# A change to a kernel

A Trainium2 kernel in Tile for eight cores. Each change is traced through the code before it is run; then its result is given, and at the end why.

## The inputs

From the reference program:

~~~python
kernel_name = 'mk_flamingo_gated_d1_seqx_r4_2bcc33'
~~~

The reference program's inputs, by name, type and shape, before any split over the cores:

~~~text
x: bfloat16 [8, 256, 512]
ctx_2048: bfloat16 [8, 256, 512]
mask_Bx1x2048_fk1: bfloat16 [8, 1, 512]
g_xattn: bfloat16 [1]
g_ffn: bfloat16 [1]
L0_xattn_Wq: bfloat16 [256, 256]
L0_xattn_bq: bfloat16 [256]
L0_xattn_Wk: bfloat16 [256, 256]
L0_xattn_bk: bfloat16 [256]
L0_xattn_Wv: bfloat16 [256, 256]
L0_xattn_bv: bfloat16 [256]
L0_ffn_Wr: bfloat16 [32, 512]
L0_ffn_U: bfloat16 [32, 512, 16]
L0_ffn_V: bfloat16 [32, 16, 512]
L0_ffn_attr: bfloat16 [32, 32]
L0_ffn_Wa: bfloat16 [1, 32]
~~~

## The kernel

This version passes the check below.

~~~python
from concourse import bass, mybir
from concourse.libnrt import PhysicalAddress
from concourse.masks import make_identity
from concourse.replica_groups import get_dma_mask_from_physical
import concourse.tile as tile
F32 = mybir.dt.float32
BF16 = mybir.dt.bfloat16
ALU = mybir.AluOpType
ACTF = mybir.ActivationFunctionType
ET = mybir.EngineType
AX = mybir.AxisListType
R8 = ("core_a", "core_b", "hbm")
T = 512
EPS = 1e-5
LIM_K, LIM_Q = 450.0, 200.0
def input_shard_spec():
    return {
        "x": (R8, None, None),
        "ctx_2048": (R8, None, None),
        "mask_Bx1x2048_fk1": (R8, None, None),
    }
def logical_to_phys(logical, node):
    for k in range(128):
        pa = PhysicalAddress.from_phys(k, node_id=node)
        if pa.to_logical() == logical:
            return pa
    raise AssertionError(logical)
def kernel(tc: tile.TileContext, ins: dict, outs: list) -> None:
    nc = tc.nc
    x_d, c_d, m_d = ins["x"], ins["ctx_2048"], ins["mask_Bx1x2048_fk1"]
    out = outs[0]
    V, G, S, P = nc.vector, nc.gpsimd, nc.scalar, nc.tensor
    FG = [(0, 128), (128, 64), (192, 64)]
    with (
        tc.sbuf_pool(name="const", bufs=1) as cp,
        tc.sbuf_pool(name="work", bufs=2) as wp,
        tc.sbuf_pool(name="epool", bufs=6) as ep,
        tc.psum_pool(name="ps_s", bufs=3) as ps_s,
        tc.psum_pool(name="ps_acc", bufs=1) as ps_acc,
        tc.psum_pool(name="ps_w", bufs=1) as ps_w,
    ):
        x_sb = cp.tile([128, 2, T], BF16, name="x_sb")
        ctx_sb = cp.tile([128, 2, T], BF16, name="ctx_sb")
        w_sb = cp.tile([128, 3, 2, 256], BF16, name="w_sb")
        nc.sync.dma_start(out=x_sb[:, 0], in_=x_d[0, 0:128, :])
        S.dma_start(out=x_sb[:, 1], in_=x_d[0, 128:256, :])
        nc.sync.dma_start(out=w_sb[:, 0], in_=ins["L0_xattn_Wk"].rearrange("(a p) c -> p a c", p=128))
        S.dma_start(out=w_sb[:, 1], in_=ins["L0_xattn_Wq"].rearrange("(a p) c -> p a c", p=128))
        nc.sync.dma_start(out=ctx_sb[:], in_=c_d[0].rearrange("(a p) t -> p a t", p=128))
        S.preload_act_table_set("natural_log_exp_and_others")
        nc.sync.dma_start(out=w_sb[:, 2], in_=ins["L0_xattn_Wv"].rearrange("(a p) c -> p a c", p=128))
        ident = cp.tile([128, 128], BF16, name="ident")
        ones = cp.tile([128, 128], BF16, name="ones")
        bpad = cp.tile([1, 2, 16, 32], BF16, name="bpad")
        wT = cp.tile([128, 2, 2, 16, 32], BF16, name="wT")
        V.memset(bpad[:], 0.0)
        V.memset(ones[:], 1.0)
        V.memset(bpad[:, 0, :, 16:17], 1.0)
        V.memset(bpad[:, 1, :, 17:18], 999424.0)
        V.memset(wT[:], 0.0)
        eps_t = cp.tile([128, 1], F32, name="eps_t")
        V.memset(eps_t[:], EPS)
        ones_t = cp.tile([128, 128], BF16, name="ones_t")
        V.memset(ones_t[:], 1.0 / T)
        bones = cp.tile([128, 4], BF16, name="bones")
        lim = cp.tile([128, 2], F32, name="lim")
        V.memset(lim[:, 0:1], LIM_K)
        V.memset(lim[:, 1:2], LIM_Q)
        mhalf = cp.tile([128, 1], F32, name="mhalf")
        V.memset(mhalf[:], -0.5)
        bvb = cp.tile([128, 256], BF16, name="bvb")
        msk = cp.tile([128, 4], BF16, name="msk")
        gg = cp.tile([128, 2], BF16, name="gg")
        for bi, nm in enumerate(("L0_xattn_bk", "L0_xattn_bq")):
            G.dma_start(out=bpad[:, bi, :, 0:16], in_=ins[nm].rearrange("(o h d) -> o h d", o=1, d=16))
        G.affine_select(ident[:], ones[:], [[-1, 128]], ALU.is_equal, 0.0, base=0, channel_multiplier=1)
        G.dma_start(out=msk[:], in_=m_d[0, 0].rearrange("(p c) -> p c", c=4))
        G.dma_start(out=bvb[:], in_=ins["L0_xattn_bv"].rearrange("(o c) -> o c", o=1).broadcast_to([128, 256]))
        G.dma_start(out=gg[:, 0:1], in_=ins["g_xattn"].rearrange("(o c) -> o c", o=1).broadcast_to([128, 1]))
        G.dma_start(out=gg[:, 1:2], in_=ins["g_ffn"].rearrange("(o c) -> o c", o=1).broadcast_to([128, 1]))
        wr_sb = cp.tile([32, T], BF16, name="wr_sb")
        nc.sync.dma_start(out=wr_sb[:], in_=ins["L0_ffn_Wr"][:, :])
        attr_sb = cp.tile([32, 32], BF16, name="attr_sb")
        nc.sync.dma_start(out=attr_sb[:], in_=ins["L0_ffn_attr"][:, :])
        wa_sb = cp.tile([32, 1], BF16, name="wa_sb")
        nc.sync.dma_start(out=wa_sb[:], in_=ins["L0_ffn_Wa"].rearrange("o a -> a o"))
        xg = []
        for g, (lo, n) in enumerate(FG[0:1]):
            xt = cp.tile([n, T], BF16, name=f"xg{g}")
            nc.sync.dma_start(out=xt[:], in_=x_d[0, lo : lo + n, :])
            xg.append(xt)
        u_sb = cp.tile([128, 32, 64], BF16, name="u_sb")
        nc.sync.dma_start(out=u_sb[:], in_=ins["L0_ffn_U"].rearrange("s (p c) r -> p s (c r)", c=4))
        v_sb = cp.tile([128, 4, T], BF16, name="v_sb")
        for qq in range(4):
            nc.sync.dma_start(
                out=v_sb[32 * qq : 32 * qq + 32],
                in_=ins["L0_ffn_V"].rearrange("s (m q) h -> q s m h", q=4)[qq],
            )
        st = cp.tile([128, 2, V.BN_STATS_DIM], F32, name="st")
        mv = cp.tile([128, 2, 2], F32, name="mv")
        xn = cp.tile([128, 2, T], BF16, name="xn")
        rstd = cp.tile([128, 2], F32, name="rstd")
        wvT = cp.tile([128, 2, 256], BF16, name="wvT")
        bias = cp.tile([128, 8], F32, name="bias")
        kT = cp.tile([128, 4, T], BF16, name="kT")
        qT = cp.tile([128, 4, T], BF16, name="qT")
        vaug = cp.tile([128, 4, 16, 17], BF16, name="vaug")
        def w_half(wi, o, pool, tag, eng):
            pt = pool.tile([128, 2, 128], BF16, name="pt", tag=tag)
            for a in range(2):
                P.transpose(pt[:, a], w_sb[:, wi, o, a * 128 : (a + 1) * 128], ident[:])
            eng(wT[:, wi, :, 8 * o : 8 * o + 8, 0:16], pt[:].rearrange("p a (h d) -> p a h d", d=16))
        def project(i, which, pool, tag, act=False):
            src = ctx_sb if which == 0 else xn
            dst = kT if which == 0 else qT
            pp = pool.tile([128, T], F32, name="pp", tag=tag)
            for a in range(2):
                P.matmul(
                    pp[:],
                    wT[:, which, a].rearrange("p h d -> p (h d)")[:, i * 128 : (i + 1) * 128],
                    src[:, a],
                    start=a == 0,
                    stop=a == 1,
                )
            kq[i, which] = pp
            if act is not None:
                evac_kq(i, which, act)
        kq = {}
        sqk = {}
        okc, okn = {}, {}
        def square(i, which, eng):
            t = cp.tile([128, T], BF16, name=f"sqk{which}{i}")
            src = (kT if which == 0 else qT)[:, i]
            eng.tensor_tensor(t[:], src, src, ALU.mult)
            sqk[i, which] = t
        def check_norms(i0):
            ch = ps_w.tile([128, 2, 2, 4, 4], F32, name="ch", tag="w")
            for w in range(2):
                for i in range(2):
                    for c in range(4):
                        P.matmul(
                            ch[:, w, i, c], sqk[i0 + i, w][:, c * 128 : (c + 1) * 128], bones[:], start=True, stop=True
                        )
            mx = cp.tile([128, 2], F32, name=f"mx{i0}")
            V.tensor_reduce(mx[:], ch[:].rearrange("p w i c j -> p w (i c j)"), AX.X, ALU.max)
            okc[i0] = cp.tile([128, 2], BF16, name=f"okc{i0}")
            V.tensor_tensor(okc[i0][:], mx[:], lim[:], ALU.is_le)
        def count_ok(i0):
            cn = ps_w.tile([1, 1], F32, name="cn", tag="w")
            for w in range(2):
                P.matmul(cn[:], okc[i0][:, w : w + 1], ones[:, 0:1], start=w == 0, stop=w == 1)
            okn[i0] = cp.tile([1, 1], mybir.dt.int32, name=f"okn{i0}")
            V.tensor_copy(okn[i0][:], cn[:])
        def evac_kq(i, which, act):
            pp = kq.pop((i, which))
            dst = kT if which == 0 else qT
            o = dst[:, i].rearrange("k (c p) -> k c p", c=4)
            r = pp[:].rearrange("k (p c) -> k c p", c=4)
            b = bias[:, 4 * which + i : 4 * which + i + 1]
            if act == "split":
                S.activation(o[:, 0:2], r[:, 0:2], ACTF.Identity, bias=b)
                V.tensor_scalar(o[:, 2:4], r[:, 2:4], b, None, ALU.add)
            elif act:
                S.activation(o, r, ACTF.Identity, bias=b)
            else:
                V.tensor_scalar(o, r, b, None, ALU.add)
        def v_weights(pool, tag):
            pt = pool.tile([128, 2, 256], BF16, name="ptv", tag=tag)
            for a in range(2):
                for o in range(2):
                    P.transpose(pt[:, a, o * 128 : (o + 1) * 128], w_sb[:, 2, o, a * 128 : (a + 1) * 128], ident[:])
            V.tensor_copy(wvT[:], pt[:])
        bvm = cp.tile([128, 4, 256], BF16, name="bvm")
        def project_v():
            pp = ps_s.tile([128, 4, 256], F32, name="ppv", tag="sp")
            for c in range(4):
                for a in range(2):
                    P.matmul(
                        pp[:, c],
                        ctx_sb[:, a].rearrange("k (p c) -> k c p", c=4)[:, c],
                        wvT[:, a],
                        start=a == 0,
                        stop=a == 1,
                    )
            return pp
        def evac_v(pp):
            for c in range(4):
                V.scalar_tensor_tensor(
                    vaug[:, c, :, 0:16],
                    pp[:, c].rearrange("p (h d) -> p h d", d=16),
                    msk[:, c : c + 1],
                    bvm[:, c].rearrange("p (h d) -> p h d", d=16),
                    ALU.mult,
                    ALU.add,
                )
        tg = cp.tile([128, 2], F32, name="tg")
        tmg = cp.tile([128, 4], F32, name="tmg")
        def gates():
            V.tensor_scalar(tg[:], tg[:], 1.0, None, ALU.add)
            V.reciprocal(tg[:], tg[:])
            V.tensor_scalar(tg[:], tg[:], -2.0, 1.0, ALU.mult, ALU.add)
            V.tensor_scalar(tmg[:], msk[:], tg[:, 0:1], None, ALU.mult)
        xc = cp.tile([128, 2, T], BF16, name="xc")
        xcT = cp.tile([128, 4, 256], BF16, name="xcT")
        wrT = cp.tile([128, 4, 32], BF16, name="wrT")
        aw = cp.tile([128, 32], F32, name="aw")
        def prep_x():
            pt = ps_w.tile([128, 2, 4, 128], BF16, name="ptx", tag="w")
            for a in range(2):
                for c in range(4):
                    P.transpose(pt[:, a, c], xc[:, a].rearrange("k (p c) -> k c p", c=4)[:, c], ident[:])
            for a in range(2):
                V.tensor_copy(xcT[:, :, a * 128 : (a + 1) * 128], pt[:, a])
        def prep_router():
            pt = ps_w.tile([128, 5, 32], BF16, name="ptr", tag="w")
            for c in range(4):
                P.transpose(pt[:, c], wr_sb[:].rearrange("k (p c) -> k c p", c=4)[:, c], ident[0:32, 0:32])
            P.transpose(pt[0:32, 4], attr_sb[:], ident[0:32, 0:32])
            V.tensor_copy(wrT[:], pt[:, 0:4])
            atT = cp.tile([32, 32], BF16, name="atT")
            V.tensor_copy(atT[:], pt[0:32, 4])
            war = cp.tile([32, 128], BF16, name="war")
            V.tensor_copy(war[:], wa_sb[:].broadcast_to([32, 128]))
            pz = ps_w.tile([128, 32], F32, name="pz", tag="w")
            P.matmul(pz[:], war[:], atT[:], start=True, stop=True)
            awl = cp.tile([128, 32], F32, name="awl")
            V.tensor_copy(awl[:], pz[:])
            S.activation(aw[:], awl[:], ACTF.Exp, scale=-1.0)
        def router_gate():
            V.tensor_scalar(aw[:], aw[:], 1.0, None, ALU.add)
            V.reciprocal(aw[:], aw[:])
        uc = cp.tile([128, 4, T], BF16, name="uc")
        def prep_u(c):
            V.tensor_copy(
                uc[:, c].rearrange("p (r s) -> p r s", r=16),
                u_sb[:, :, c * 16 : (c + 1) * 16].rearrange("p s r -> p r s"),
            )
        at_t = [cp.tile([128, 4, n], BF16, name=f"at{g}") for g, (lo, n) in enumerate(FG)]
        x2_t = [cp.tile([128, 4, n], BF16, name=f"x2_{g}") for g, (lo, n) in enumerate(FG)]
        xz_t = [cp.tile([128, 4, n], BF16, name=f"xz{g}") for g, (lo, n) in enumerate(FG)]
        sq_t = [cp.tile([128, 4, n], BF16, name=f"sq{g}") for g, (lo, n) in enumerate(FG)]
        GRP = [(0, 0), (0, 64), (1, 0), (2, 0)]
        lands = [cp.tile([n, 8, T], BF16, name=f"land{g}") for g, (lo, n) in enumerate(FG)]
        with tc.collective(
            replica_groups=[list(range(8))], shared_outs=[l[:] for l in lands], sems=3
        ) as cc:
            es = {}
            accs = {}
            def burst(n, hold=False, pre=0):
                i, c = divmod(n, 4)
                held = None
                for pair in range(2):
                    sp = ps_s.tile([128, 2, T], F32, name="sp", tag="sp")
                    if pair == 0:
                        for _ in range(pre):
                            P.matmul(sp[:, 0], ident[:], x_sb[:, 0], start=True, stop=True)
                    for jj in range(2):
                        j = pair * 2 + jj
                        P.matmul(
                            sp[:, jj],
                            kT[32 * j : 32 * j + 32, i, c * 128 : (c + 1) * 128],
                            qT[32 * j : 32 * j + 32, i, :],
                            start=True,
                            stop=True,
                        )
                    e = ep.tile([128, 2, T], BF16, name="e")
                    es[n, pair] = e
                    def act(e=e, sp=sp):
                        S.activation(e[:], sp[:], ACTF.Exp, scale=0.25)
                    if hold and pair == 1:
                        held = act
                    else:
                        act()
                return held
            def pv(n, pair, e=None, acc=None):
                i, c = divmod(n, 4)
                first = c == 0 and pair == 0
                if acc is None:
                    if first:
                        accs[i] = ps_acc.tile([128, T], F32, name="acc", tag="acc")
                    acc = accs[i]
                    e = es.pop((n, pair))
                av = acc[:, 0:272].rearrange("p (c h e) -> p c h e", c=4, h=4)
                for jj in range(2):
                    j = pair * 2 + jj
                    for tcn in range(4):
                        P.matmul(
                            av[:, tcn, j],
                            e[:, jj, tcn * 128 : (tcn + 1) * 128],
                            vaug[:, c, 4 * i + j],
                            start=first and jj == 0 and tcn == 0,
                            stop=pair == 1 and c == 3 and jj == 1 and tcn == 3,
                            skip_group_check=True,
                        )
            def normalise(i, last):
                g, off = GRP[i]
                av = accs[i][:, 0:272].rearrange("p (c h e) -> p c h e", c=4, h=4)
                at, x2 = (t[:, :, off : off + 64] for t in (at_t[g], x2_t[g]))
                r = wp.tile([128, 4, 4], F32, name="r")
                V.tensor_scalar(r[:], av[:, :, :, 16], 1e-36, None, ALU.max)
                V.reciprocal(r[:], r[:])
                V.tensor_tensor(r[:], r[:], tmg[:].unsqueeze(2).broadcast_to([128, 4, 4]), ALU.mult)
                V.tensor_tensor(
                    at.rearrange("p c (h d) -> p c h d", d=16),
                    av[:, :, :, 0:16],
                    r[:].unsqueeze(3).broadcast_to([128, 4, 4, 16]),
                    ALU.mult,
                )
                E = V if i >= 2 else G
                E.tensor_tensor(x2, at, xcT[:, :, 64 * i : 64 * i + 64], ALU.add)
            def exact_max(i0, acc):
                mrow = cp.tile([1, 2, T], BF16, name=f"mrow{i0}")
                for i in range(2):
                    nc.sync.dma_start(
                        out=mrow[:, i].rearrange("o (c p) -> o c p", c=4),
                        in_=m_d[0].rearrange("o (p c) -> o c p", c=4),
                    )
                V.tensor_scalar(mrow[:], mrow[:], 1.0, None, ALU.subtract)
                for j in range(4):
                    nc.sync.dma_start(out=kT[32 * j + 17 : 32 * j + 18, i0 : i0 + 2], in_=mrow[:])
                nm = cp.tile([128, 4, 8], BF16, name=f"nm{i0}")
                mxr = cp.tile([128, 1], F32, name=f"mxr{i0}")
                for h in range(8):
                    i, j = i0 + h // 4, h % 4
                    for c in range(4):
                        sp = ps_w.tile([128, T], F32, name="spm", tag="w")
                        P.matmul(
                            sp[:],
                            qT[32 * j : 32 * j + 32, i, c * 128 : (c + 1) * 128],
                            kT[32 * j : 32 * j + 32, i, :],
                            start=True,
                            stop=True,
                        )
                        V.tensor_reduce(mxr[:], sp[:], AX.X, ALU.max)
                        V.tensor_scalar(nm[:, c, h : h + 1], mxr[:], -1.0, None, ALU.mult)
                nt = ps_w.tile([8, 4, 128], BF16, name="nt", tag="w")
                for c in range(4):
                    P.transpose(nt[:, c], nm[:, c], ident[:])
                nms = cp.tile([8, T], BF16, name=f"nms{i0}")
                V.tensor_copy(nms[:], nt[:].rearrange("h c p -> h (c p)"))
                for h in range(8):
                    i, j = i0 + h // 4, h % 4
                    nc.sync.dma_start(out=qT[32 * j + 16 : 32 * j + 17, i], in_=nms[h : h + 1, :])
                for n in range(4 * i0, max(es)[0] + 1):
                    i, c = divmod(n, 4)
                    for pair in range(2):
                        pending = (n, pair) in es
                        e = es[n, pair] if pending else ep.tile([128, 2, T], BF16, name="e")
                        for jj in range(2):
                            j = pair * 2 + jj
                            sp = ps_w.tile([128, T], F32, name="spr", tag="w")
                            P.matmul(
                                sp[:],
                                kT[32 * j : 32 * j + 32, i, c * 128 : (c + 1) * 128],
                                qT[32 * j : 32 * j + 32, i, :],
                                start=True,
                                stop=True,
                            )
                            S.activation(e[:, jj], sp[:], ACTF.Exp, scale=0.25)
                        if not pending:
                            pv(n, pair, e=e, acc=acc)
            def guard(i0):
                engines = [ET.PE, ET.DVE, ET.Activation, ET.SP]
                ok = nc.values_load(okn[i0][:], engines=engines, min_val=0, max_val=256)
                with tc.If(ok < 256, preferred_fallthrough_block=False):
                    exact_max(i0, accs[i0])
            def ffn(g):
                lo, n = FG[g]
                last = g == 2
                at, x2, xz, sq = at_t[g], x2_t[g], xz_t[g], sq_t[g]
                def bank(shape, nm):
                    if last:
                        return ps_s.tile(shape, F32, name=nm, tag="sp")
                    return ps_w.tile(shape, F32, name=nm, tag="w")
                def attn_back(dst, start):
                    for c in range(4):
                        P.matmul(
                            dst.rearrange("k (p c) -> k c p", c=4)[:, c], at[:, c], ident[:], start=start and c == 0,
                            stop=not start and c == 3, skip_group_check=True,
                        )
                if last:
                    stt = bank([128, T], "stt")[:]
                    hub = bank([128, T], "hub")[:]
                else:
                    stt = hub = bank([128, T], "stt")[:]
                mean, sc, ss = stt[:, 0:n], stt[0:n, 128:160], stt[0:n, 160:161]
                if n == 64:
                    hu = hub[:, 192:448].rearrange("k (m t) -> k m t", m=4)
                for c in range(4):
                    P.matmul(mean, ones_t[:], at[:, c], start=c == 0, stop=c == 3)
                V.tensor_tensor(xz[:], x2[:], mean.unsqueeze(1).broadcast_to([128, 4, n]), ALU.subtract)
                V.tensor_tensor(sq[:], xz[:], xz[:], ALU.mult)
                if not last:
                    yield
                for c in range(4):
                    P.matmul(sc, xz[:, c], wrT[:, c], start=c == 0, stop=c == 3)
                for c in range(4):
                    P.matmul(ss, sq[:, c], ones_t[:, 0:1], start=c == 0, stop=c == 3)
                if n == 128:
                    scs = wp.tile([n, 33], F32, name=f"scs{g}")
                    V.tensor_copy(scs[:], stt[0:n, 128:161])
                    sc, ss = scs[:, 0:32], scs[:, 32:33]
                def hidden(hu, ms=range(4)):
                    for m in ms:
                        for c in range(4):
                            P.matmul(
                                hu[:, m],
                                uc[:, c, m * 128 : (m + 1) * 128],
                                xz[:, c],
                                start=c == 0,
                                stop=c == 3,
                            )
                if last:
                    hidden(hu)
                rs = wp.tile([n, 1], F32, name=f"rs{g}")
                if last:
                    S.activation(rs[:], ss, ACTF.Ln, bias=eps_t[0:n])
                    S.activation(rs[:], rs[:], ACTF.Exp, scale=-0.5)
                else:
                    var = wp.tile([n, 1], F32, name=f"var{g}")
                    V.tensor_scalar(var[:], ss, EPS, None, ALU.add)
                    G.tensor_tensor(rs[:], var[:], mhalf[0:n], ALU.pow)
                m8 = wp.tile([n, 8], F32, name=f"m8{g}")
                V.max(m8[:], sc)
                d = wp.tile([n, 32], F32, name=f"d{g}")
                V.tensor_scalar(d[:], sc, m8[:, 0:1], None, ALU.subtract)
                if not last:
                    yield
                p = wp.tile([n, 32], F32, name=f"p{g}")
                z = wp.tile([n, 1], F32, name=f"z{g}")
                S.activation(p[:], d[:], ACTF.Exp, scale=rs[:], accum_out=z[:])
                hus = wp.tile([128, 4, n], BF16, name=f"hus{g}")
                if g == 1:
                    yield
                if not last:
                    if n == 128:
                        hu = bank([128, 4, n], "hu")[:]
                    hidden(hu)
                V.tensor_copy(hus[:], hu)
                if last:
                    gx = hub[:, 448 : 448 + n]
                    xa = ps_acc.tile([n, T], F32, name="xa", tag="acc")[:]
                    P.matmul(xa, ident[:, 64:128], x_sb[:, 1], start=True, stop=False, skip_group_check=True)
                    attn_back(xa, False)
                    xs = wp.tile([n, T], F32, name=f"xs{g}")
                    S.copy(xs[:], xa)
                elif g == 0:
                    yield
                mp = wp.tile([n, 4, 32], BF16, name=f"mp{g}")
                s2 = wp.tile([n, 1], F32, name=f"s2{g}")
                ga = wp.tile([n, 1], F32, name=f"ga{g}")
                junk = wp.tile([n, 32], F32, name=f"junk{g}")
                hg = wp.tile([128, 4, n], BF16, name=f"hg{g}")
                V.scalar_tensor_tensor(
                    mp[:],
                    sc.unsqueeze(1).broadcast_to([n, 4, 32]),
                    m8[:, 1:2],
                    p[:].unsqueeze(1).broadcast_to([n, 4, 32]),
                    ALU.is_ge,
                    ALU.mult,
                    accum_out=s2[:],
                )
                def expand(src):
                    P.matmul(gx, src[:].rearrange("k q s -> k (q s)"), ident[0:n, 0:n], start=True, stop=True)
                    V.tensor_tensor(hg[:], gx.unsqueeze(1).broadcast_to([128, 4, n]), hus[:], ALU.mult)
                if last:
                    expand(mp)
                V.scalar_tensor_tensor(junk[:], mp[:, 0], 4.0, aw[0:n], ALU.mult, ALU.mult, accum_out=ga[:])
                rr = wp.tile([n, 1], F32, name=f"rr{g}")
                co = wp.tile([n, 1], F32, name=f"co{g}")
                rt = wp.tile([n, 1], F32, name=f"rt{g}")
                V.scalar_tensor_tensor(rr[:], z[:], 4e-8, s2[:], ALU.mult, ALU.add)
                V.tensor_tensor(rt[:], rs[:], tg[0:n, 1:2], ALU.mult)
                V.reciprocal(rr[:], rr[:])
                V.tensor_tensor(rt[:], rt[:], rr[:], ALU.mult)
                V.scalar_tensor_tensor(co[:], ga[:], 0.8, rr[:], ALU.mult, ALU.mult)
                V.scalar_tensor_tensor(co[:], co[:], 3.6, rt[:], ALU.add, ALU.mult)
                if not last:
                    mpc = wp.tile([n, 4, 32], BF16, name=f"mpc{g}")
                    V.tensor_scalar(mpc[:], mp[:], co[:], None, ALU.mult)
                    yield
                    gx = bank([128, n], "gx")[:]
                    expand(mpc)
                    yield
                y = bank([n, T], "y")
                yo = wp.tile([n, T], BF16, name=f"yo{g}")
                if g == 1:
                    P.matmul(y[:], ident[:, 0:64], x_sb[:, 1], start=True, stop=False, skip_group_check=True)
                    attn_back(y[:], False)
                    yield
                elif g == 0:
                    attn_back(y[:], True)
                for m in range(4):
                    P.matmul(y[:], hg[:, m], v_sb[:, m], start=last and m == 0, stop=m == 3, skip_group_check=True)
                if last:
                    V.scalar_tensor_tensor(yo[:], y[:], co[:], xs[:], ALU.mult, ALU.add)
                elif g == 1:
                    S.copy(yo[:], y[:])
                else:
                    V.tensor_tensor(yo[:], y[:], xg[g][:], ALU.add)
                send(g, yo)
            def send(g, yo):
                lo, n = FG[g]
                sem = cc.sems[g]
                for arm in tc.SwitchCoreId([ET.Pool, ET.SP], n=128):
                    base = arm.logical - arm.logical % 8
                    rank = arm.logical % 8
                    pas = [logical_to_phys(base + r, arm.node_id_4) for r in range(8)]
                    masks = [get_dma_mask_from_physical(pa.phys, pas[0].phys) for pa in pas]
                    if rank:
                        cc.remote_dma(
                            lands[g][:, rank],
                            yo[:],
                            remote_sem=sem,
                            pid=pas[0].pnc,
                            routing_id=pas[0].rid,
                            dma_engine_mask=masks[rank],
                        )
                    else:
                        if g == 0:
                            cc.wait_entry_barrier(synchronizes=[l[:] for l in lands])
                        nc.sync.dma_start(out=out[0, lo : lo + n, :], in_=yo[:])
                        cc.wait_inc(sem, sum(bin(m).count("1") for m in masks[1:]), acquire=[lands[g][:]])
                        nc.sync.dma_start(
                            out=out[1:8, lo : lo + n, :].rearrange("b t h -> t b h"), in_=lands[g][:, 1:8]
                        )
            with tc.manual_schedule(engines={ET.PE, ET.DVE, ET.Activation}):
                warm = ps_w.tile([128, T], F32, name="warm", tag="w")
                def warm_up(k):
                    for _ in range(k):
                        P.matmul(warm[:, 0:128], ones[:], ones[:], start=True, stop=True)
                warm_up(26)
                V.bn_stats(st[:, 0], x_sb[:, 0])
                V.bn_stats(st[:, 1], x_sb[:, 1])
                for a in range(2):
                    V.bn_aggr(mv[:, a], st[:, a : a + 1])
                S.activation(rstd[:], mv[:, :, 1], ACTF.Ln, bias=eps_t[:])
                S.activation(rstd[:], rstd[:], ACTF.Exp, scale=-0.5)
                w_half(0, 0, ps_s, "sp", V.tensor_copy)
                w_half(1, 0, ps_s, "sp", S.copy)
                warm_up(4)
                for a in range(2):
                    V.tensor_scalar(xn[:, a], x_sb[:, a], mv[:, a, 0:1], rstd[:, a : a + 1], ALU.subtract, ALU.mult)
                project(0, 0, ps_s, "sp", act=None)
                warm_up(2)
                bps = ps_acc.tile([128, 8], F32, name="bps", tag="acc")
                for n in range(8):
                    P.matmul(
                        bps[:, n : n + 1],
                        bpad[:, n // 4].rearrange("o h d -> o (h d)")[:, (n % 4) * 128 : (n % 4 + 1) * 128],
                        ones[0:1, 0:1],
                        start=True,
                        stop=True,
                    )
                S.copy(bias[:], bps[:])
                evac_kq(0, 0, False)
                project(0, 1, ps_s, "sp", act=True)
                v_weights(ps_w, "w")
                for c in range(4):
                    G.tensor_copy(vaug[:, c, :, 16], msk[:, c : c + 1].broadcast_to([128, 16]))
                    V.tensor_scalar(bvm[:, c], bvb[:], msk[:, c : c + 1], None, ALU.mult)
                G.affine_select(bones[:], ones[:, 0:4], [[-32, 4]], ALU.is_ge, 0.0, base=0, channel_multiplier=1)
                G.affine_select(bones[:], bones[:], [[32, 4]], ALU.is_ge, 0.0, base=15, channel_multiplier=-1)
                burst(0)
                ppv = project_v()
                w_half(0, 1, ps_w, "w", V.tensor_copy)
                w_half(1, 1, ps_acc, "acc", V.tensor_copy)
                evac_v(ppv)
                for a in range(2):
                    V.tensor_scalar(xc[:, a], x_sb[:, a], mv[:, a, 0:1], None, ALU.subtract)
                def dummy(k):
                    wd = ps_w.tile([128, T], F32, name="wd", tag="w")
                    for _ in range(k):
                        P.matmul(wd[:], ident[:], x_sb[:, 0], start=True, stop=True)
                gens = {}
                def step(g):
                    def run():
                        if g not in gens:
                            gens[g] = ffn(g)
                        next(gens[g], None)
                    return run
                def proj(i, w):
                    return lambda: project(i, w, ps_w, "w")
                def u(c):
                    return lambda: prep_u(c)
                def gate_exp():
                    S.activation(tg[:], gg[:], ACTF.Exp, scale=2.0)
                def sqr(i, w, eng):
                    return lambda: square(i, w, eng)
                fill = {
                    0: [proj(1, 0), gate_exp, sqr(0, 0, G), sqr(0, 1, G), sqr(1, 0, G)],
                    1: [proj(1, 1), sqr(1, 1, V)],
                    2: [gates, prep_router],
                    3: [lambda: count_ok(0), prep_x, u(0), u(1)],
                    4: [proj(2, 0), sqr(2, 0, G)],
                    5: [proj(2, 1), sqr(2, 1, G), u(2), u(3)],
                    6: [proj(3, 0), sqr(3, 0, G), router_gate],
                    7: [proj(3, 1), sqr(3, 1, V)],
                    9: [],
                    10: [step(0)],
                    11: [step(0)],
                    12: [step(0)],
                    13: [step(1)],
                    14: [step(1)],
                    15: [lambda: dummy(2)],
                }
                late = {
                    2: [lambda: check_norms(0)],
                    3: [lambda: guard(0)],
                    8: [lambda: check_norms(2), lambda: count_ok(2), step(0)],
                    9: [step(0), lambda: guard(2)],
                    11: [step(0)],
                    13: [step(1)],
                    15: [step(1), step(1)],
                }
                for n in range(16):
                    if n == 14:
                        step(1)()
                    held = burst(n + 1, hold=n == 10, pre={7: 1, 8: 2, 9: 2, 10: 1}.get(n, 0)) if n < 15 else None
                    edge = n > 0 and n % 4 == 0
                    if edge:
                        pv(n - 1, 1)
                        normalise(n // 4 - 1, False)
                    for f in fill.get(n, []):
                        f()
                    if held:
                        held()
                    if n > 1 and n % 4 == 1:
                        pv(n - 1, 0)
                    if n > 0 and not edge:
                        pv(n - 1, 1)
                    if not edge:
                        pv(n, 0)
                    for f in late.get(n, []):
                        f()
                pv(15, 1)
                step(1)()
                normalise(3, True)
                step(2)()
~~~

## The check

Each version is built for the chip and then run in the instruction-level simulator with its race detector on. The run must end, and the outputs must be finite and agree with the reference within bounds. A version can fail by a data race, a semaphore race, a deadlock, NaN or inf, wrong values, a read of memory that it has not written, or a refusal by the build. The simulator fills memory that was never written with NaN and refuses most reads of bytes that still belong to an earlier tile. Tile gives a tile its slot at its first write; tiles of one tag take their slots in the order in which the code first writes them, while other ready work may be reordered; a deadlock over slots is found when the kernel is built. The race detector takes semaphore waits and drains, with what follows from them, as order. Queue order serves between TensorE's matmuls and transposes, except in the row-tile case below; on another engine it does not order a compute instruction's write after an earlier compute instruction's read, whatever the distance. It also counts as data races, when nothing orders them, two engines on one PSUM bank and 32-partition quadrant, reads included; two matmuls from different row tiles of one tiling mode into one bank and quadrant; and two Pool instructions in which different Q7 cores both read or both write the same 16 partitions, the cores being counted from each operand's start partition. A wait on an engine's compute instruction covers its earlier compute instructions. Most reads of SBUF or PSUM bytes last written under another tensor's name are refused, padding included.

## Change 1, to the kernel above

~~~diff
--- before.py
+++ after.py
@@ -232,7 +232,7 @@
             V.reciprocal(aw[:], aw[:])
         uc = cp.tile([128, 4, T], BF16, name="uc")
         def prep_u(c):
-            V.tensor_copy(
+            G.tensor_copy(
                 uc[:, c].rearrange("p (r s) -> p r s", r=16),
                 u_sb[:, :, c * 16 : (c + 1) * 16].rearrange("p s r -> p r s"),
             )
@@ -380,11 +380,13 @@
                             stop=not start and c == 3, skip_group_check=True,
                         )
                 if last:
-                    stt = bank([128, T], "stt")[:]
+                    st2 = bank([128, 2, T], "stt")
+                    stt, sst = st2[:, 0], st2[:, 1]
                     hub = bank([128, T], "hub")[:]
                 else:
                     stt = hub = bank([128, T], "stt")[:]
-                mean, sc, ss = stt[:, 0:n], stt[0:n, 128:160], stt[0:n, 160:161]
+                    sst = stt
+                mean, sc, ss = stt[:, 0:n], stt[0:n, 128:160], sst[0:n, 160:161]
                 if n == 64:
                     hu = hub[:, 192:448].rearrange("k (m t) -> k m t", m=4)
                 for c in range(4):
@@ -592,12 +594,12 @@
                     0: [proj(1, 0), gate_exp, sqr(0, 0, G), sqr(0, 1, G), sqr(1, 0, G)],
                     1: [proj(1, 1), sqr(1, 1, V)],
                     2: [gates, prep_router],
-                    3: [lambda: count_ok(0), prep_x, u(0), u(1)],
-                    4: [proj(2, 0), sqr(2, 0, G)],
-                    5: [proj(2, 1), sqr(2, 1, G), u(2), u(3)],
-                    6: [proj(3, 0), sqr(3, 0, G), router_gate],
-                    7: [proj(3, 1), sqr(3, 1, V)],
-                    9: [],
+                    3: [lambda: count_ok(0)],
+                    4: [proj(2, 0), sqr(2, 0, G), u(0)],
+                    5: [proj(2, 1), sqr(2, 1, G), u(1), prep_x],
+                    6: [proj(3, 0), sqr(3, 0, G), router_gate, u(2)],
+                    7: [proj(3, 1), sqr(3, 1, V), u(3)],
+                    9: [lambda: count_ok(2)],
                     10: [step(0)],
                     11: [step(0)],
                     12: [step(0)],
@@ -608,8 +610,8 @@
                 late = {
                     2: [lambda: check_norms(0)],
                     3: [lambda: guard(0)],
-                    8: [lambda: check_norms(2), lambda: count_ok(2), step(0)],
-                    9: [step(0), lambda: guard(2)],
+                    8: [lambda: check_norms(2), step(0)],
+                    9: [lambda: guard(2), step(0)],
                     11: [step(0)],
                     13: [step(1)],
                     15: [step(1), step(1)],
~~~

### Trace

1. The hunks in order.
 - `prep_u`: `V.tensor_copy` becomes `G.tensor_copy`. It touches `uc`, `u_sb`, and the Pool and DVE queues.
 - `ffn`, last group: `stt` becomes plane 0 of `st2`, shape [128, 2, T], in `ps_s` tag "sp". `sst` is plane 1, and `hub` keeps its own "sp" tile. For the other groups `sst = stt`.
 - `ss` is now taken from `sst[0:n, 160:161]`.
 - `fill`: `prep_x` moves from 3 to 5. The `u(c)` calls spread over 4 to 7. `count_ok(2)` moves from late 8 to fill 9.
 - `late`: 8 becomes `check_norms(2), step(0)`. 9 becomes `guard(2), step(0)`, where it was `step(0), guard(2)`.

2. `G.tensor_copy` operands: is either one illegal on Pool? `u_sb` and `uc` are `cp` tiles, so both are in SBUF. The Trainium skill (GPSIMD) bars only PSUM operands and lists `tensor_copy` among the common operations. Output and input both start at partition 0 over 128 partitions, so core k handles 16k..16k+15 in every such copy, the same partitions as in the neighbouring `square(..., G)` and `normalise` instructions. The four copies write disjoint `uc[:, c]`. The first reader is `hidden(hu)` of group 0, reached at fill 11 or later, after `u(3)` at fill 7. Tile supplies the Pool-to-PE wait. This closes.

3. `st2` space: 2 × 512 × 4 = 4096 bytes, two banks. The existing "sp" tiles `sp` [128, 2, T] and `ppv` [128, 4, 256] have the same size, so a slot stays two banks. Three slots give 6 banks, plus one for "acc" and one for "w", 8 in all. In the last `ffn` the "sp" tiles are `st2`, `hub` and `y`: three tiles for three slots, after all bursts. This closes.

4. `st2` content: who writes `sst[0:64, 160:161]` before its read? The four matmuls `P.matmul(ss, sq[:, c], ones_t[:, 0:1], start=c == 0, ...)` write it, and then `S.activation(rs[:], ss, ACTF.Ln, ...)` reads it. The first sets `start`, which clears the written-bits of bank 1 of `st2` only, so neither `mean` nor `sc` in bank 0 is disturbed. ScalarE reads bank 1 while `V.max(m8[:], sc)` reads bank 0, so the two engines use different banks. This closes.

5. Does anything read `xcT` before the moved `prep_x`? The only writer is `V.tensor_copy(xcT[:, :, a * 128 : (a + 1) * 128], pt[:, a])` in `prep_x`. The reader is `E.tensor_tensor(x2, at, xcT[:, :, 64 * i : 64 * i + 64], ALU.add)` in `normalise`.
 - Trip n = 3: fill 3 now holds only `count_ok(0)`.
 - Trip n = 4: `edge` is true, so `pv(3, 1)` and `normalise(0, False)` run before the fill list. With i = 0, E is G and the read covers `xcT[:, :, 0:64]`.
 - Trip n = 5: `prep_x` is traced for the first time.
 The read precedes every write of `xcT` in the code. No dependency can make it wait for a later write, and `xcT` has no other initialisation. This is a real fault: group 0's `x2` would hold unwritten data.

6. `count_ok(2)` in fill 9: which tile holds the single "w" slot then? `ps_w` has `bufs=1`, and every tile of that pool shares tag "w".
 - Late 8: `check_norms(2)` writes `ch`, and `mx` reads it, after which it can be released. Then `step(0)` starts `ffn(0)`: `stt = hub = bank([128, T], "stt")[:]` is a "w" tile, written by `P.matmul(mean, ...)` and read by the `xz` subtraction. Then `if not last: yield` stops the generator.
 - When it resumes, `P.matmul(sc, xz[:, c], wrT[:, c], ...)` and `P.matmul(ss, ...)` write that same `stt`, and `V.tensor_copy(scs[:], stt[0:n, 128:161])` reads it. Thus `stt` cannot be released after the first step.
 - Fill 9: `count_ok(2)` creates `cn = ps_w.tile([1, 1], F32, name="cn", tag="w")` and writes it with two matmuls.
 - Late 9: `guard(2)` runs, and only then `step(0)` resumes.

7. Can `cn` get the slot? It needs the release of `stt`, which waits for the `scs` copy, which waits for the `sc` and `ss` matmuls. Those stand behind the `cn` matmuls on TensorE. The loop sits under `tc.manual_schedule(engines={ET.PE, ET.DVE, ET.Activation})`, so PE keeps the written order and the scheduler cannot pull the `sc` matmuls forward. The circle is: `cn` write → release of `stt` → `scs` copy → `sc` matmul → `cn` write. It depends on no timing. In the earlier order `count_ok(2)` preceded `step(0)` in late 8, so `cn` was finished before `stt` began.

8. `guard(2)` before `step(0)` repeats the circle: `exact_max` takes `spm`, `nt` and `spr` from tag "w" while `stt` is still open. The `tc.If` block is scheduled as a unit, so the resumption cannot enter it. The second closing also fails, independently of step 7.

9. The other moves in tag "w": `prep_x` in fill 5 follows `project(2, 1)`, whose `pp` is evacuated at once, and `ptx` is copied out inside `prep_x`. `project(3, 0)` and `project(3, 1)` then follow in turn. Late 8 has `ch` consumed before `stt`. Nothing is held across those places.

10. Step count for group 0: late 8, late 9, fill 10, fill 11, late 11 and fill 12, as before, so the generator's later pieces keep their positions.

11. Weighing: two faults stand. The read of `xcT` at n = 4 precedes its only writer, and would show as a read of unwritten memory once the instructions run, unless tracing refuses it sooner. The circle on the one "w" slot at n = 9 is certain on every schedule, and slot deadlocks are found during the build, before any simulated read. The forecast is that the build stops on a deadlock between `cn` and `stt`. The unwritten `xcT` read is the second candidate.

Verdict before the run: it deadlocks (chance of passing: 2 in 100).

### Result

The version deadlocked.

~~~text
concourse.bass_interp.DeadlockException: Deadlock detected!
Tile cn_988 (needed by I-989, InstMatmult from kernel.py::152) is waiting for a slot of tag 'w' of pool 'ps_w' (bufs=1); all of that tag's slots are held by stt_969.
If the tiles on a line above must be live at the same time, raise bufs= for their tag or give some of them another tag.
Core 0, ins I-990, InstMatmult from kernel.py::152 deadlocked waiting for instruction I-989, InstMatmult from kernel.py::152 to start in instruction I-990
Core 0, ins I-992, InstTensorCopy from kernel.py::154 deadlocked waiting for instruction I-990, InstMatmult from kernel.py::152 to complete in instruction I-992
Core 0, ins I-994, InstMatmult from kernel.py::288 deadlocked waiting for instruction I-990, InstMatmult from kernel.py::152 to start in instruction I-994
Core 0, ins I-995, InstMatmult from kernel.py::288 deadlocked waiting for instruction I-994, InstMatmult from kernel.py::288 to start in instruction I-995
Core 0, ins I-996, InstMatmult from kernel.py::288 deadlocked waiting for instruction I-995, InstMatmult from kernel.py::288 to start in instruction I-996
Core 0, ins I-998, InstMatmult from kernel.py::288 deadlocked waiting for instruction I-995, InstMatmult from kernels/tile
~~~

## Trying a fix

Steps 6 and 7 found it: `cn_988`, needed by I-989, is `count_ok(2)`'s tile, and `stt_969` is group 0's bank, holding the one 'w' slot. `ffn(0)` must start after `guard(2)`, which also cures step 8; `prep_x` must precede `normalise(0)`, step 5's fault.

~~~diff
--- before.py
+++ after.py
@@ -595,7 +595,7 @@
                     1: [proj(1, 1), sqr(1, 1, V)],
                     2: [gates, prep_router],
-                    3: [lambda: count_ok(0)],
+                    3: [lambda: count_ok(0), prep_x],
                     4: [proj(2, 0), sqr(2, 0, G), u(0)],
-                    5: [proj(2, 1), sqr(2, 1, G), u(1), prep_x],
+                    5: [proj(2, 1), sqr(2, 1, G), u(1)],
                     6: [proj(3, 0), sqr(3, 0, G), router_gate, u(2)],
                     7: [proj(3, 1), sqr(3, 1, V), u(3)],
@@ -611,6 +611,6 @@
                     2: [lambda: check_norms(0)],
                     3: [lambda: guard(0)],
-                    8: [lambda: check_norms(2), step(0)],
-                    9: [lambda: guard(2), step(0)],
+                    8: [lambda: check_norms(2)],
+                    9: [lambda: guard(2), step(0), step(0)],
                     11: [step(0)],
                     13: [step(1)],
~~~

With no open `stt`, `cn` follows `ch` in the 'w' slot, and the tiles of `guard(2)` follow `cn`. Two steps in late 9 keep group 0 at six calls, so fill 10 still resumes at the same yield. `xcT` is written in trip 3, before its first read in trip 4. The new `st2` bank and the Pool copies of `uc` have not run yet; they are the remaining risk, and it looks small. Chance of passing: 88 in 100.

The patched version passed the check.

It was not run on a chip. The patch cures the circle and the early read of `xcT`. It gives up the first segment of `ffn(0)` in trip 8 and the move of `prep_x` out of `fill` 3. "`ffn(0)` must start after `guard(2)`" is too strong: by the code, two `step(0)` calls in `late` 8 would also finish `stt` before `cn`. No run tested a hunk alone.

## Why change 1 failed

A one-slot tag cannot pass to a new tile while the old one still has an access that a fixed engine order puts behind the new tile's first write. `bufs=1` on `ps_w` and the written order of `ET.PE` make that binding here. Before the change, `count_ok(2)` ran in `late` 8 ahead of group 0's first `step(0)`, and `step(0)` resumed before `guard(2)`, so neither met an open `stt`.

On a chip. The build stops while the instructions are being ordered, so no program exists and nothing reaches a chip.

The trace in hindsight. Steps 6 and 7 decided it. Step 2 is false where it puts `hidden(hu)` at "`fill` 11 or later": the segments run in `late` 8, `late` 9, then `fill` 10, and the third holds `hidden(hu)`. That is still after `u(3)` at `fill` 7, and the patched version also reaches it at `fill` 10.

Neither step 5's early read of `xcT` nor step 8's circle through `guard(2)` was shown by a run, since the build stopped first. The code supports both, and the patched version has neither.

To carry over. When a change moves calls across the steps of a generator that keeps a tile of a one-slot tag open over a `yield`, list every tile of that tag first written between the opening step and the step that last touches the tile, under an engine order that is fixed.
